# A change to a kernel

A Trainium2 kernel in raw Bass. Each change is traced through the code before it is run; then its result is given, and at the end why.

## The inputs

From the reference program:

~~~python
kernel_name = 'mk_adaln_attn_ffn_d1_seqx_r4_74dc9a'
~~~

The reference program's inputs, by name, type and shape:

~~~text
x: float32 [64, 64, 256]
itok_B_0_15: int32 [64]
itok_B_0_3: int32 [64]
L0_cond_weight: float32 [16, 256, 256]
L0_cond_bias: float32 [16, 256]
L0_attn_Wq: float32 [256, 256]
L0_attn_bq: float32 [256]
L0_attn_Aq: float32 [8, 256]
L0_attn_Bq: float32 [256, 8]
L0_attn_Wk: float32 [256, 256]
L0_attn_bk: float32 [256]
L0_attn_Ak: float32 [8, 256]
L0_attn_Bk: float32 [256, 8]
L0_attn_Wv: float32 [256, 256]
L0_attn_bv: float32 [256]
L0_attn_Av: float32 [8, 256]
L0_attn_Bv: float32 [256, 8]
L0_attn_Wo: float32 [256, 256]
L0_attn_bo: float32 [256]
L0_attn_Ao: float32 [8, 256]
L0_attn_Bo: float32 [256, 8]
L0_attn_rezero: float32 [1]
L0_cond2_lora_A: float32 [4, 16, 256]
L0_cond2_lora_B: float32 [4, 256, 16]
L0_cond2_lang_embed: float32 [4, 256]
L0_ffn_Ws1: float32 [256, 1024]
L0_ffn_bs1: float32 [1024]
L0_ffn_Ws2: float32 [512, 256]
L0_ffn_bs2: float32 [256]
L0_ffn_We1: float32 [12, 256, 1536]
L0_ffn_be1: float32 [12, 1536]
L0_ffn_We2: float32 [12, 768, 256]
L0_ffn_be2: float32 [12, 256]
L0_ffn_Wr: float32 [256, 12]
L0_ffn_br: float32 [12]
~~~

## The kernel

This version passes the check below. Parts that the changes do not touch are left out, as marked.

~~~python
import numpy as np
import concourse.bass as bass
from concourse import mybir
from contextlib import ExitStack
P = 128
B, S, D = 64, 64, 256
H, HD = 16, 16
NCAT, NLANG, RANK, LR = 16, 4, 16, 8
NE, HR, HS = 12, 768, 512
TAU = 1.5
TOK = B * S
NT = TOK // P
KC = D // P
U = 2 * P
NLR = NLANG * RANK
TW = NLR + NLANG + 1
TWP = 72
W_COL, ID_COL = TW, TW + 1
NS = (2 * TOK + NE * (P - 1)) // P
CH = 256
NJ = HR // CH
EW = 2 * HR
E2 = HR // P * D
RING = 6
# ... lines 25 to 38 stand in the diff
            return ctx.enter_context(nc.sbuf_tensor(name, shape, dt))
        def sem(name):
            return ctx.enter_context(nc.semaphore(name))
        x2_dram = nc.dram_tensor("x2_dram", [TOK, D], f32).ap()
        slot_rows = nc.dram_tensor("slot_rows", [NS * P, TWP], f32).ap()
        consts = sb("consts", [P, sum(CONST_COLS.values())])
        col, at = {}, 0
# ... lines 46 to 48 left out
        ident = col["ident"]
        w1m = sb("w1_merged", [P, NE * EW + 2 * HS])
        lrows = sb("token_rows", [P, NT, TWP])
# ... lines 52 to 56 left out
        be2_bc = sb("be2_bc", [P, NE * D])
        stage = sb("stage", [P, NJ * 1024])
        bs2_bc = sb("bs2_bc", [P, D])
        arena = sb("arena", [P, NE * E2 + HS // P * D])
        class Cut:
# ... lines 62 to 64 left out
            def __call__(self, *shape, parts=P):
# ... lines 66 to 70 left out
                assert self.at <= self.flat.shape[1]
                if len(shape) == 1:
                    return ap
                names = "abcde"[:len(shape)]
# ... lines 75 to 86 stand in the diff
        vD = [cut(2, 8, 34) for _ in range(2)]
        probs = cut(1024)
        probsT = cut(8, P)
        onorm = cut(D)
        oT = cut(KC, P)
        x2 = [cut(D) for _ in range(2)]
        x2T = cut(KC, P)
        trow = cut(TWP)
        trowT = cut(P)
# ... lines 96 to 116 stand in the diff
        tok_id = sb("tok_id", [P, NT + 1], i32)
        tri_b = sb("tri_b", [P, P], bf16)
        ones_b = sb("ones_b", [P, P], bf16)
        cut = Cut(be2_bc)
        r_a, r_b, r_m1, r_m2 = [cut(NT, NE) for _ in range(4)]
        r_max1, r_max2, r_s, r_d = [cut(NT) for _ in range(4)]
        r_n, r_tiles, r_end, r_base, r_one = [cut(NE) for _ in range(5)]
        r_et = cut(NS, NE)
# ... lines 125 to 130 stand in the diff
        actT_sb = [cut(2, P) for _ in range(NJ)]
        y_sb = [cut(D) for _ in range(YR)]
        cut = Cut(lrows)
        s_row = [cut(TWP) for _ in range(RING)]
        s_rowT = [cut(P) for _ in range(2)]
        cut = Cut(ltT)
        w1x = [cut(EW, parts=TW) for _ in range(2)]
        gated_be2 = [cut(D) for _ in range(2)]
        cut = Cut(stage)
        sh_g = [cut(U) for _ in range(2)]
        sh_aT = [cut(HS // P, U) for _ in range(2)]
# ... lines 142 to 160 stand in the diff
        d_w2, d_be2, d_scatter, gate_col = sem("d_w2"), sem("d_be2"), sem("d_scatter"), sem("gate_col")
        merge_ps, merge_sb, r_gap, r_exp, r_chosen, r_rank, r_slots, r_gates, r_done = [sem(n) for n in (
            "merge_ps", "merge_sb", "r_gap", "r_exp", "r_chosen", "r_rank", "r_slots", "r_gates", "r_done")]
        d_row = [sem(f"d_row{s}") for s in range(RING)]
        d_add = sem("d_add")
        w1x_ok = [sem(f"w1x_ok{j}") for j in range(NJ)]
        (rowT_ps, rowT_sb, h_ps, g_ok, act_ok, gb_ok, y_ps, y_ok) = [sem(n) for n in (
            "rowT_ps", "rowT_sb", "h_ps", "g_ok", "act_ok", "gb_ok", "y_ps", "y_ok")]
        d_cx = [sem(f"d_cx{s}") for s in range(2)]
        d_out = [sem(f"d_out{s}") for s in range(2)]
# ... lines 171 to 211 stand in the diff
            return ds(e * EW + j * 2 * CH, 2 * CH)
        def copy_first(engine, copy, t, s, j):
            e = engine.value_load(expert_of[0:1, ds(t, 1)], min_val=0, max_val=NE - 1)
            copy(w1x[s % 2][:, j * 2 * CH:(j + 1) * 2 * CH], w1m[0:TW, w1_cols(e, j)]).then_inc(w1x_ok[j], 1)
        n_merge = NE * NJ + HS // CH
# ... lines 217 to 262 stand in the diff
                load_tile(i + 3, False)
# ... lines 264 to 275 stand in the diff
            for i in range(2 * NE + 3, NT + 1):
                store_x2(i - 1, i % 2 == 0)
                if i + 3 < NT:
                    load_tile(i + 3, i % 2 == 0)
            sp.wait_ge(lg_sb, NT)
            sp.wait_ge(kept_t, NT)
# ... lines 282 to 296 stand in the diff
            with sp.Fori(0, NE) as e:
                for v in range(2):
                    store_out(2 * e + v, v)
                load_second(e)
                for v in range(2):
                    sp.wait_ge(d_out[v], 16 * e + 16)
                    load_x2(2 * e + (v + 2), v)
            for u in range(NE, NT // 2):
                for v in range(2):
                    store_out(2 * u + v, v)
                if u < NT // 2 - 1:
                    for v in range(2):
                        sp.wait_ge(d_out[v], 16 * u + 16)
                        load_x2(2 * u + 2 + v, v)
                if u == NT // 2 - 3:
                    sp.wait_ge(r_done, 1)
                    sp.dma_start(be2_bc[:, :], a["L0_ffn_be2"].rearrange("e n -> (e n)").partition_broadcast(P)
                                 ).then_inc(d_be2, 16)
            def load_rows(t, s):
                if not (isinstance(t, int) and t < RING):
                    sp.wait_ge(d_add, 16 * t - 16 * (RING - 1))
                sp.dma_start(s_row[s], slot_rows[ds(t * P, P), :]).then_inc(d_row[s], 16)
            sp.wait_ge(d_scatter, 16 * 2 * NT)
# ... lines 320 to 323 left out
                    load_rows(RING * q + s, s)
            for s in range(NS % RING):
# ... lines 326 to 332 stand in the diff
            nc.gpsimd.memset(ones_b[:, :], 1.0).then_inc(s_zero, 1)
            nc.gpsimd.memset(trow, 1.0).then_inc(s_zero, 1)
            def residual(i, odd):
                s = int(odd)
# ... lines 337 to 343 stand in the diff
                pool.wait_ge(xbo_sb, i + 1)
                nc.gpsimd.tensor_tensor(x_res[s], x_res[s], c_sb, ALU.add).then_inc(xres_sb, 1)
            def keep(i):
                pool.wait_ge(t_sb, i + 1)
                nc.gpsimd.tensor_copy(lrows[:, ds(i, 1), 0:NLR].rearrange("p o n -> p (o n)"),
# ... lines 349 to 374 stand in the diff
                    residual_c(i + 1, not odd)
                keep(i - 1)
            tile_steps(1, True)
            tile_steps(2, False)
            with pool.Fori(0, NE) as e:
                tile_steps(2 * e + 3, True)
                tile_steps(2 * e + 4, False)
            for i in range(2 * NE + 3, NT):
# ... lines 383 to 389 stand in the diff
                nc.gpsimd.tensor_copy(lrows[:, :, W_COL:W_COL + 1].rearrange("p t o -> p (t o)"),
                                      gate[:, k, :]).then_inc(gate_col, 1)
                pool.wait_ge(gate_col, k + 1)
                for i in range(NT):
                    pool.indirect_dma_start(slot_rows, bass.IndirectOffsetOnAxis(slot[:, k, i:i + 1], 0),
                                            lrows[:, i, :], None).then_inc(d_scatter, 16)
                pool.wait_ge(d_scatter, 16 * NT * (k + 1))
            def add_rows(t, s):
# ... lines 398 to 400 left out
                pool.wait_ge(d_dummy, 16)
                pool.indirect_dma_start(out_rows,
                                        bass.IndirectOffsetOnAxis(s_row[s][:, ID_COL:ID_COL + 1].bitcast(u32), 0),
                                        y_sb[t % YR], None, compute_op=ALU.add).then_inc(d_add, 16)
            pool.wait_ge(r_done, 1)
            pool.wait_ge(sh_ps, 4 * (TOK // U))
# ... lines 407 to 414 left out
                add_rows(t, t % RING)
            pool.wait_ge(d_add, 16 * NS)
# ... lines 417 to 444 stand in the diff
            def q_copy(i):
                act.wait_ge(q_ps, i + 1)
# ... lines 447 to 449 left out
                last.then_inc(q_sb, 1)
            def exps(i):
                act.wait_ge(shift_sb, i + 1)
                nc.scalar.activation(probs, probs, ACT.Exp).then_inc(prob_sb, 1)
            def pT_copy(i):
                act.wait_ge(pT_ps, 2 * i + 1)
                copy(probsT[:, 0:4, :].rearrange("p a n -> p (a n)"), ps[:, 0, :]).then_inc(pTa_sb, 1)
            def oT_copy(i):
                act.wait_ge(oT_ps, i + 1)
                copy(oT, ps[:, 7, 0:D].rearrange("p (c n) -> p c n", c=KC)).then_inc(oT_sb, 1)
            def x2T_copy(i):
                act.wait_ge(x2T_ps, i + 1)
                copy(x2T, ps[:, 7, 0:D].rearrange("p (c n) -> p c n", c=KC)).then_inc(x2T_sb, 1)
            def tT_copy(i):
                act.wait_ge(tT_ps, i + 1)
                if not isinstance(i, int) or i > 0:
                    act.wait_ge(kept_tT, i)
                copy(trowT[0:TW, :], ps[0:TW, 7, 0:P]).then_inc(tT_sb, 1)
# ... lines 468 to 474 stand in the diff
                    oT_copy(i - 1)
                if merge_a:
                    merge_copy(*merge_a)
                exps(i)
                if one_more:
                    q_copy(i + 1)
# ... lines 481 to 496 stand in the diff
                tile_steps(1 + j, merge_b=(j, w1m[0:NLR + NLANG, at_col:at_col + 2 * CH]))
            with act.Fori(0, NE) as e:
# ... lines 499 to 517 left out
            def gelus(t, s, more=True):
                for j in range(NJ):
                    act.wait_ge(h_ps, 3 * t + (j + 1))
                    nc.scalar.activation(g_sb[j], ps[:, j, CH:2 * CH], ACT.Gelu).then_inc(g_ok, 1)
# ... lines 522 to 524 left out
            act.wait_ge(sh_ps, 4 * (TOK // U))
# ... lines 526 to 533 left out
        def _(dve):
            links = [0]
            def link(ins):
                links[0] += 1
# ... lines 538 to 544 stand in the diff
            for lang in range(NLANG):
                V.tensor_scalar(lang_hot[:, :, lang], lang_f, float(lang), None, ALU.is_equal)
            dve.wait_ge(s_zero, 3)
            for s in range(2):
                for h in range(2):
                    V.tensor_copy(vD[s][:, :, :, 32 + h],
                                  col["kv"][:, h:h + 1].unsqueeze(2).to_broadcast([P, 2, 8]))
# ... lines 552 to 557 stand in the diff
                dve.wait_ge(d_cb[s], 2 * turn(i, odd))
                if not isinstance(i, int) or i > 0:
                    dve.wait_ge(xres_sb, i)
                V.tensor_tensor(c_sb, ps[:, 5, 0:D], cond_bias[s], ALU.add).then_inc(c_ok, 1)
            def k_spread(i):
                dve.wait_ge(kv_ps, i + 1)
# ... lines 564 to 568 left out
                last.then_inc(k_sb, 1)
            def v_spread(i, odd):
# ... lines 571 to 577 left out
                last.then_inc(v_sb, 1)
            scores = ps[:, 0:4, 0:256].rearrange("p g (h k) -> p g h k", k=S)
            def shift(i):
                dve.wait_ge(s_ps, i + 1)
                V.tensor_reduce(smax.rearrange("p (g h) -> p g h", g=4), scores, AX.X, ALU.max).then_inc(max_sb, 1)
                dve.wait_ge(max_sb, i + 1)
                if not isinstance(i, int) or i > 0:
                    dve.wait_ge(pT_ps, 2 * i)
                V.tensor_tensor(probs.rearrange("p (g h k) -> p g h k", g=4, k=S), scores,
                                smax.rearrange("p (g h) -> p g h", g=4).unsqueeze(3).to_broadcast([P, 4, 4, S]),
                                ALU.subtract).then_inc(shift_sb, 1)
# ... lines 589 to 592 left out
            def normalize(i):
# ... lines 594 to 596 left out
                V.tensor_tensor(onorm.rearrange("p (a h d) -> p a h d", h=2, d=HD),
                                o_acc[:, :, 0:32].rearrange("p a (h d) -> p a h d", h=2),
                                rsum.rearrange("p (a h) -> p a h", h=2).unsqueeze(3).to_broadcast([P, 8, 2, HD]),
                                ALU.mult).then_inc(o_sb, 1)
            def x2_add(i, odd):
                s = int(odd)
                dve.wait_ge(att_ps, i + 1)
                dve.wait_ge(xres_sb, i + 1)
                if not (isinstance(i, int) and i < 2):
                    dve.wait_ge(d_x2[s], turn(i, odd) - 16)
                V.tensor_tensor(x2[s], ps[:, 7, 0:D], x_res[s], ALU.add).then_inc(x2_sb, 1)
            def t_mask(i):
# ... lines 609 to 615 left out
                V.tensor_copy(trow[:, NLR:NLR + NLANG], hot).then_inc(t_sb, 1)
            def logit_copy(i):
                dve.wait_ge(lg_ps, i + 1)
                V.tensor_scalar(logits[:, ds(i, 1), :].rearrange("p o n -> p (o n)"), ps[:, 7, 0:NE], 1.0 / TAU, None,
                                ALU.mult).then_inc(lg_sb, 1)
            def tile_steps(i, odd, first=False):
                one_more, two_more = not isinstance(i, int) or i + 1 < NT, not isinstance(i, int) or i + 2 < NT
                shift(i)
                if one_more:
                    k_spread(i + 1)
                    v_spread(i + 1, not odd)
                if not first:
                    x2_add(i - 1, not odd)
                pT_copy(i)
                if not first:
                    t_mask(i - 1)
                normalize(i)
                if two_more:
                    c_add(i + 2, odd)
# ... lines 635 to 640 stand in the diff
            tile_steps(0, False, first=True)
            tile_steps(1, True)
            tile_steps(2, False)
# ... lines 644 to 663 left out
            def chosen_experts():
                V.tensor_tensor(chosen.rearrange("p (t e) -> p t e", e=NE), r_m1, r_m2, ALU.add).then_inc(r_chosen, 1)
# ... lines 666 to 684 left out
            def gates():
# ... lines 686 to 688 left out
                V.tensor_tensor(gate[:, 1, :], gate[:, 0, :], r_d, ALU.mult).then_inc(r_gates, 1)
            def tile_experts():
# ... lines 691 to 693 left out
                V.tensor_scalar(expert_of[:, :], r_ef[0:1, :], -1.0, None, ALU.add).then_inc(r_done, 1)
            def sh_multiply(u, half):
                for c in range(4):
                    dve.wait_ge(shg_ok, 4 * u + (c + 1))
                    V.tensor_tensor(sh_aT[half][:, c, :], ps[:, 2 * (c % 2), 0:U], sh_g[c % 2],
                                    ALU.mult).then_inc(sha_ok, 1)
            def combine(u, v, half):
                n = 2 * u + v
                dve.wait_ge(d_cx[v], 16 * u + 16)
                V.tensor_tensor(c_x2[v], c_x2[v], bs2_bc[:, :], ALU.add).then_inc(bs2_ok, 1)
                dve.wait_ge(bs2_ok, n + 1)
# ... lines 705 to 710 stand in the diff
            largest(r_a, r_max2, r_m2)
            chosen_experts()
# ... lines 713 to 747 left out
            def rowT_copy(t, s):
                dve.wait_ge(rowT_ps, t + 1)
                V.tensor_copy(s_rowT[s % 2][0:TW, :], ps[0:TW, 7, 0:P]).then_inc(rowT_sb, 1)
            def multiply(n, j):
                dve.wait_ge(g_ok, n + 1)
                V.tensor_tensor(actT_sb[j].rearrange("p c n -> p (c n)"), ps[:, j, 0:CH], g_sb[j],
                                ALU.mult).then_inc(act_ok, 1)
            def gate_bias(t, s):
                e = dve.value_load(expert_of[0:1, ds(t, 1)], min_val=0, max_val=NE - 1)
                V.tensor_scalar(gated_be2[s % 2], be2_bc[:, ds(e * D, D)], s_row[s][:, W_COL:W_COL + 1], None,
                                ALU.mult).then_inc(gb_ok, 1)
            def add_bias(t, s):
# ... lines 760 to 763 left out
                V.scalar_tensor_tensor(out=y_sb[s % YR], in0=ps[:, 3 + s % 2, 0:D],
                                       scalar=s_row[s][:, W_COL:W_COL + 1], in1=gated_be2[s % 2],
                                       op0=ALU.mult, op1=ALU.add).then_inc(y_ok, 1)
# ... lines 767 to 780 left out
            dve.wait_ge(sh_ps, 4 * (TOK // U))
# ... lines 782 to 788 left out
            routed_tiles(NS // RING, last=True)
            add_bias(NS - 1, (NS - 1) % RING)
# ... lines 791 to 836 stand in the diff
                pe.wait_ge(c_ok, i + 1)
                for c in range(KC):
                    last = tr(ps[:, 5, c * P:(c + 1) * P], c_sb[:, c * P:(c + 1) * P], ident)
                last.then_inc(cT_ps, 1)
            def project(i):
                pe.wait_ge(cT_sb, i + 1)
                if not isinstance(i, int) or i > 0:
                    pe.wait_ge(k_sb, i)
                    pe.wait_ge(v_sb, i)
# ... lines 846 to 859 left out
                last.then_inc(kv_ps, 1)
                transposed(0, 5, D).then_inc(q_ps, 1)
            def score(i):
                pe.wait_ge(q_sb, i + 1)
                pe.wait_ge(k_sb, i + 1)
# ... lines 865 to 877 left out
                last.then_inc(s_ps, 1)
# ... lines 879 to 918 left out
            def row_transpose(i):
                pe.wait_ge(t_sb, i + 1)
                tr(ps[0:TW, 7, 0:P], trow[:, 0:TW], ident).then_inc(tT_ps, 1)
            def router(i):
                pe.wait_ge(tT_sb, i + 1)
                mm(ps[:, 7, 0:NE], trowT[0:TW, :], wr[0:TW, :], start=True, stop=True).then_inc(lg_ps, 1)
            def merge(n, j, arrived):
                pe.wait_ge(d_stage[j], arrived)
# ... lines 927 to 932 left out
            def tile_steps(i, odd, first=False, merge_a=None, merge_b=None):
                one_more, two_more = not isinstance(i, int) or i + 1 < NT, not isinstance(i, int) or i + 2 < NT
                score(i)
                if one_more:
                    c_transpose(i + 1)
                if not first:
                    o_transpose(i - 1)
                if merge_a:
                    merge(*merge_a)
                if one_more:
                    project(i + 1)
                if not first:
                    output(i - 1)
# ... lines 946 to 953 stand in the diff
                    low_rank(i - 1)
                attend(i, odd)
                if not first:
                    row_transpose(i - 1)
                if two_more:
# ... lines 959 to 969 stand in the diff
            tile_steps(2, False, merge_b=(1, 1, 32))
            with pe.Fori(0, NE) as e:
                i = 2 * e + 3
                tile_steps(i, True, merge_a=(3 * e + 2, 0, 32 * e + 64), merge_b=(3 * e + 3, 1, 32 * e + 64))
                tile_steps(i + 1, False, merge_b=(3 * e + 4, 2, 32 * e + 32))
            for i in range(2 * NE + 3, NT):
                tile_steps(i, i % 2 == 1)
            o_transpose(NT - 1)
            output(NT - 1)
            x2_transpose(NT - 1, True)
# ... lines 980 to 1000 left out
            def ranks():
# ... lines 1002 to 1007 left out
                mm(ps[:, 7, 0:n], ones_b[:, :], chosen, start=True, stop=True).then_inc(r_rank, 1)
# ... lines 1009 to 1016 left out
            pe.wait_ge(d_w1bias, 16 * len(be1_rows))
# ... lines 1018 to 1031 left out
            def first_layer(t, s, j):
# ... lines 1033 to 1035 left out
                for g in range(2):
                    for c in range(2):
                        at = g * CH + c * P
# ... lines 1039 to 1064 left out
            pe.wait_ge(d_w2, 16 * NE)
# ... lines 1066 to 1074 left out
def shape_constants():
    c = np.zeros((P, sum(CONST_COLS.values())), np.float32)
    at, p = 0, np.arange(P)
    cols = {
        "ident": np.eye(P), "tri": (p[:, None] < p[None, :]),
        "kmask": ((p[:, None] % 32) // HD == np.arange(2)[None, :]),
        "kv": (p[:, None] // S == np.arange(2)[None, :]),
        "count_down": np.broadcast_to(NE - np.arange(NE), (P, NE)),
        "tile_start": np.broadcast_to(P * np.arange(NT), (P, NT)),
        "slot_tile": np.broadcast_to(np.arange(NS), (P, NS)),
    }
    for name, n in CONST_COLS.items():
        c[:, at:at + n] = cols[name]
        at += n
    ali = np.zeros((2, P + H * S), np.float32)
    ali[0, :P] = 1.0
    ali[1, :P] = p % S
    slopes = np.array([0.5 ** (m * 8 + g * 2 + h) for g in range(4) for m in range(2) for h in range(2)])
# ... lines 1093 to 1112 stand in the diff
    out = nc.dram_tensor("out_0_dram", (TOK + P, D), mybir.dt.float32, kind="ExternalOutput").ap()
    adaln_attn_moe(nc, args, out)
    r = run_bass_kernel_spmd(nc, [arrays], core_ids=[0])
    return r.results[0]["out_0_dram"][:TOK].reshape(B, S, D)
~~~

## The check

Each version is built for the chip and then run in the instruction-level simulator with its race detector on. The run must end, and the outputs must be finite and agree with the reference within bounds. A version can fail by a data race, a semaphore race, a deadlock, NaN or inf, wrong values, a read of memory that it has not written, or a refusal by the build. The simulator fills memory that was never written with NaN and refuses most reads of bytes that still belong to an earlier tile.

## Change 1, to the kernel above

~~~diff
--- before.py
+++ after.py
@@ -25,14 +25,14 @@
 YR = 3
 NEG = -3.0e38
 CONST_COLS = dict(ident=P, tri=P, kmask=2, kv=2, count_down=NE, tile_start=NT, slot_tile=NS)
+SMALL_COLS = dict(wr_raw=KC * NE, bq=KC, bk=KC, rz=1, wr=NE)
+ALI = P + H * S
 def adaln_attn_moe(nc, args, out):
     f32, bf16, i32, u32 = mybir.dt.float32, mybir.dt.bfloat16, mybir.dt.int32, mybir.dt.uint32
     ALU, ACT, AX = mybir.AluOpType, mybir.ActivationFunctionType, mybir.AxisListType
     ds = bass.ds
     a = args
-    x_rows = a["x"].rearrange("b s d -> (b s) d")
     out_rows = out
-    cond_w_dram = a["L0_cond_weight"].rearrange("k (c p) n -> k p c n", p=P)
     ctx = ExitStack()
     with ctx:
         def sb(name, shape, dt=f32):
@@ -75,12 +75,12 @@
                 dims = {k: v for k, v in zip(names, shape)}
                 return ap.rearrange(f"p ({' '.join(names)}) -> p {' '.join(names)}", **dims)
         cut = Cut(arena)
-        x_in = [cut(D) for _ in range(2)]
+        x_in = [cut(2 * D) for _ in range(2)]
+        xT = [x_in[s][:, D:2 * D].rearrange("p (c n) -> p c n", c=KC) for s in range(2)]
         x_res = [cut(D) for _ in range(2)]
         cond_bias = [cut(D) for _ in range(2)]
         c_sb = cut(D)
         cond_w = [cut(2, KC, D) for _ in range(2)]
-        xT = cut(KC, P)
         cT = cut(KC, P)
         qT = cut(KC, P)
         kD = cut(KC, 2, P)
@@ -96,21 +96,21 @@
         smax = cut(H)
         rsum = cut(H)
         wm = [cut(KC, D) for _ in range(4)]
-        w_raw = [cut(KC, D) for _ in range(4)]
-        a_raw = [cut(D, parts=LR) for _ in range(4)]
-        b_raw = [cut(KC, LR) for _ in range(4)]
-        bT = cut(4, D, parts=LR)
-        lora_a = cut(D, parts=NLR)
+        low_a = cut(4, D, parts=LR)
+        low_b = cut(4, D, parts=LR)
         aT = cut(KC, NLR)
-        bq_col, bk_col, bq_quarter, rz = cut(KC), cut(KC), cut(KC), cut(1)
+        small = cut(sum(SMALL_COLS.values()))
+        wr_raw = small[:, 0:KC * NE].rearrange("p (c n) -> p c n", c=KC)
+        bq_col, bk_col = small[:, KC * NE:KC * NE + KC], small[:, KC * NE + KC:KC * NE + 2 * KC]
+        rz = small[:, KC * NE + 2 * KC:KC * NE + 2 * KC + 1]
+        wr = small[:, KC * NE + 2 * KC + 1:]
+        bq_quarter = cut(KC)
         bv_half = cut(P)
         bo_bc, bo_rz = cut(D), cut(D)
-        wr_raw = cut(KC, NE)
-        wr = cut(NE)
         lang_f = cut(NT)
         lang_hot = cut(NT, NLANG)
-        ali_f = cut(P + H * S, parts=2)
-        ali = cut((P + H * S) // 2, parts=2).bitcast(bf16)
+        ali_f = cut(ALI, parts=2)
+        ali = cut(ALI // 2, parts=2).bitcast(bf16)
         ba = sb("ba", [P, KC, NLR + NLANG])
         cat_i = sb("cat_i", [1, B], i32)
         lang_i = sb("lang_i", [P, NT], i32)
@@ -125,6 +125,8 @@
         r_cmp = r_et.rearrange("p t e -> p (t e)")[:, 0:NE * NT].rearrange("p (e t) -> p e t", e=NE)
         r_ef = cut(NS)
         chosen = cut(NT * NE // 2).bitcast(bf16)
+        zero_row = be2_bc[:, 0:TWP]
+        zero_out = be2_bc[:, TWP:TWP + D]
         stage_w = [stage[:, j * 1024:(j + 1) * 1024].rearrange("p (c n) -> p c n", c=KC) for j in range(NJ)]
         cut = Cut(stage)
         g_sb = [cut(CH) for _ in range(NJ)]
@@ -142,19 +144,19 @@
         c_x2 = [cut(D) for _ in range(2)]
         ws2 = arena[:, NE * E2:].rearrange("p (k n) -> p k n", n=D)
         ps = ctx.enter_context(nc.psum_tensor("ps", [P, 8, 512], f32))
-        d_setup, d_w1bias, d_zero = sem("d_setup"), sem("d_w1bias"), sem("d_zero")
+        d_cat, d_first, d_wT, d_w1bias, d_zero = [sem(n) for n in ("d_cat", "d_first", "d_wT", "d_w1bias", "d_zero")]
         d_x = [sem(f"d_x{s}") for s in range(2)]
         d_cw = [sem(f"d_cw{s}") for s in range(2)]
         d_cb = [sem(f"d_cb{s}") for s in range(2)]
         d_x2 = [sem(f"d_x2{s}") for s in range(2)]
-        s_const, s_hot, s_sp1, s_sp1c, s_bT, s_mrg, s_mrgc = [sem(n) for n in (
-            "s_const", "s_hot", "s_sp1", "s_sp1c", "s_bT", "s_mrg", "s_mrgc")]
-        s_zero, s_id = sem("s_zero"), sem("s_id")
+        s_const, s_hot, s_sp1, s_sp1c, s_mrg, s_mrgc = [sem(n) for n in (
+            "s_const", "s_hot", "s_sp1", "s_sp1c", "s_mrg", "s_mrgc")]
+        s_zero, s_id, s_pad = sem("s_zero"), sem("s_id"), sem("s_pad")
         chain = sem("chain")
-        (xT_ps, xT_sb, c_ps, c_ok, cT_ps, cT_sb, xbo_sb, xres_sb, q_ps, q_sb, kv_ps, k_sb, v_sb, s_ps, max_sb, shift_sb,
+        (c_ps, c_ok, cT_ps, cT_sb, xbo_sb, xres_sb, q_ps, q_sb, kv_ps, k_sb, v_sb, s_ps, max_sb, shift_sb,
          prob_sb, pT_ps, pTa_sb, pTv_sb, o_ps, rsum_sb, o_sb, oT_ps, oT_sb, att_ps, x2_sb, x2T_ps, x2T_sb,
          t_ps, t_sb, tT_ps, tT_sb, lg_ps, lg_sb, kept_t, kept_tT) = [sem(n) for n in (
-             "xT_ps xT_sb c_ps c_ok cT_ps cT_sb xbo_sb xres_sb q_ps q_sb kv_ps k_sb v_sb s_ps max_sb shift_sb "
+             "c_ps c_ok cT_ps cT_sb xbo_sb xres_sb q_ps q_sb kv_ps k_sb v_sb s_ps max_sb shift_sb "
              "prob_sb pT_ps pTa_sb pTv_sb o_ps rsum_sb o_sb oT_ps oT_sb att_ps x2_sb x2T_ps x2T_sb "
              "t_ps t_sb tT_ps tT_sb lg_ps lg_sb kept_t kept_tT").split()]
         d_stage = [sem(f"d_stage{j}") for j in range(NJ)]
@@ -171,41 +173,16 @@
         d_dummy, d_ws2 = sem("d_dummy"), sem("d_ws2")
         sh_ps, shg_ok, sha_ok, shy_ps, bs2_ok, comb_ok = [sem(n) for n in (
             "sh_ps", "shg_ok", "sha_ok", "shy_ps", "bs2_ok", "comb_ok")]
-        names = "qkvo"
-        loads = [(consts[:, :], a["consts"]), (ali_f, a["alibi"])]
-        for n, c in enumerate(names):
-            loads += [(w_raw[n], a[f"L0_attn_W{c}"].rearrange("(m p) n -> p m n", p=P)),
-                      (a_raw[n], a[f"L0_attn_A{c}"]),
-                      (b_raw[n], a[f"L0_attn_B{c}"].rearrange("(m p) n -> p m n", p=P))]
-        loads += [
-            (lora_a, a["L0_cond2_lora_A"].rearrange("l r d -> (l r) d")),
-            (cat_i[:, :], a["itok_B_0_15"].unsqueeze(0)),
-            (bq_col, a["L0_attn_bq"].rearrange("(m p) -> p m", p=P)),
-            (bk_col, a["L0_attn_bk"].rearrange("(m p) -> p m", p=P)),
-            (rz, a["L0_attn_rezero"].partition_broadcast(P)),
-            (bo_bc, a["L0_attn_bo"].partition_broadcast(P)),
-            (bs2_bc[:, :], a["L0_ffn_bs2"].partition_broadcast(P)),
-            (wr_raw, a["L0_ffn_Wr"].rearrange("(c p) n -> p c n", p=P)),
-            (wr[TW - 1:TW, :], a["L0_ffn_br"].unsqueeze(0)),
-        ]
-        for c in range(KC):
-            loads.append((ba[:, c, NLR:NLR + NLANG],
-                          a["L0_cond2_lang_embed"][:, c * P:(c + 1) * P].rearrange("l p -> p l")))
-            for lang in range(NLANG):
-                loads.append((ba[:, c, lang * RANK:(lang + 1) * RANK],
-                              a["L0_cond2_lora_B"][lang, c * P:(c + 1) * P, :]))
-        for h in range(2):
-            loads.append((bv_half[h * S:(h + 1) * S, :].rearrange("p (h d) -> p h d", d=HD),
-                          a["L0_attn_bv"].rearrange("(h two d) -> two h d", two=2, d=HD)[h].partition_broadcast(S)))
-            loads.append((lang_i[h * S:(h + 1) * S, :],
-                          a["itok_B_0_3"].rearrange("(t two) -> two t", two=2)[h].partition_broadcast(S)))
-        ALL_SETUP = 16 * len(loads)
-        be1_rows = [(w1m[TW - 1:TW, 0:NE * EW].rearrange("p (e j g n) -> p g e j n", e=NE, j=NJ, g=2)[:, g],
-                     a["L0_ffn_be1"][:, g * HR:(g + 1) * HR].rearrange("e (j n) -> e j n", j=NJ).unsqueeze(0))
-                    for g in range(2)]
-        be1_rows += [(w1m[TW - 1:TW, NE * EW:].rearrange("p (j g n) -> p g j n", j=HS // CH, g=2)[:, g],
-                      a["L0_ffn_bs1"][g * HS:(g + 1) * HS].rearrange("(j n) -> j n", n=CH).unsqueeze(0))
-                     for g in range(2)]
+        first_loads = [
+            (consts[:, :], a["consts"]), (small, a["small"]), (ali_f, a["alibi"]),
+            (aT.rearrange("p c n -> p (c n)"), a["lora_aT"]), (ba[:, :, :].rearrange("p c n -> p (c n)"), a["lora_ba"]),
+            (lang_i[:, :], a["lang_of"]), (bv_half, a["bv_half"]), (bo_bc, a["bo_rows"])]
+        weight_loads = [
+            (low_a.rearrange("r n d -> r (n d)"), a["low_a"]), (low_b.rearrange("r n d -> r (n d)"), a["low_b"]),
+            (bs2_bc[:, :], a["bs2_rows"])]
+        weight_loads += [(wm[n].rearrange("p c n -> p (c n)"), a["wT"][n]) for n in range(4)]
+        ALL_FIRST, ALL_WEIGHTS = 16 * len(first_loads), 16 * len(weight_loads)
+        be1_rows = [(w1m[TW - 1:TW, :], a["be1_row"].unsqueeze(0))]
         def turn(i, odd):
             return 8 * i + (8 if odd else 16)
         def w1_cols(e, j):
@@ -217,46 +194,45 @@
         block = ctx.enter_context(nc.Block())
         @block.sync
         def _(sp):
-            for dst, src in loads[0::2]:
-                with nc.allow_non_contiguous_dma(reason="a few hundred words of biases, embeddings and ids"):
-                    sp.dma_start(dst, src).then_inc(d_setup, 16)
+            sp.dma_start(cat_i[:, :], a["itok_B_0_15"].unsqueeze(0)).then_inc(d_cat, 16)
+            for dst, src in weight_loads[0:2]:
+                sp.dma_start(dst, src).then_inc(d_wT, 16)
             def load_first(j, src):
-                for c in range(KC):
-                    sp.dma_start(stage_w[j][:, c, :].rearrange("p (g n) -> p g n", g=2),
-                                 src[c * P:(c + 1) * P].rearrange("p (g n) -> p g n", g=2)[
-                                     :, :, j * CH:(j + 1) * CH]).then_inc(d_stage[j], 16)
-            def first_of(e):
-                return a["L0_ffn_We1"][ds(e, 1), :, :].rearrange("o d n -> (o d) n")
-            for j in range(HS // CH):
-                load_first(j, a["L0_ffn_Ws1"])
-            for dst, src in be1_rows:
-                sp.dma_start(dst, src).then_inc(d_w1bias, 16)
-            sp.wait_ge(d_setup, ALL_SETUP)
+                sp.dma_start(stage_w[j].rearrange("p c n -> p (c n)"), src).then_inc(d_stage[j], 16)
+            def first_of(e, j):
+                return a["we1"][ds(e, 1), j, :, :].rearrange("o p n -> (o p) n")
+            sp.wait_ge(d_cat, 16)
             def load_tile(i, odd):
                 s = int(odd)
                 if not (isinstance(i, int) and i < 2):
                     sp.wait_ge(xbo_sb, i - 1)
                     sp.wait_ge(c_ok, i - 1)
-                sp.dma_start(x_in[s], x_rows[ds(i * P, P), :]).then_inc(d_x[s], 16)
+                sp.dma_start(x_in[s], a["x_both"][ds(i, 1), :, :].rearrange("o p n -> (o p) n")).then_inc(d_x[s], 16)
                 for b in range(2):
                     cat = sp.value_load(cat_i[0:1, ds(i * 2 + b, 1)], min_val=0, max_val=NCAT - 1)
-                    sp.dma_start(cond_w[s][:, b], cond_w_dram[ds(cat, 1), :, :, :].rearrange(
-                        "o p c n -> p (o c) n")).then_inc(d_cw[s], 16)
+                    sp.dma_start(cond_w[s][:, b].rearrange("p c n -> p (c n)"), a["cond_w"][ds(cat, 1), :, :].rearrange(
+                        "o p n -> (o p) n")).then_inc(d_cw[s], 16)
                     sp.dma_start(cond_bias[s][b * S:(b + 1) * S, :], a["L0_cond_bias"][ds(cat, 1), :].rearrange(
                         "o n -> (o n)").partition_broadcast(S)).then_inc(d_cb[s], 16)
             def store_x2(i, odd):
                 sp.wait_ge(x2_sb, i + 1)
                 sp.dma_start(x2_dram[ds(i * P, P), :], x2[int(odd)]).then_inc(d_x2[int(odd)], 16)
             load_tile(0, False)
+            for dst, src in weight_loads[2:]:
+                sp.dma_start(dst, src).then_inc(d_wT, 16)
             load_tile(1, True)
+            for j in range(HS // CH):
+                load_first(j, a["ws1"][j])
+            for dst, src in be1_rows:
+                sp.dma_start(dst, src).then_inc(d_w1bias, 16)
             load_tile(2, False)
-            load_first(2, first_of(0))
+            load_first(2, first_of(0, 2))
             load_tile(3, True)
             for i in range(1, 3):
                 store_x2(i - 1, i == 2)
                 load_tile(i + 3, i == 2)
                 sp.wait_ge(merge_ps, i)
-                load_first(i - 1, first_of(0))
+                load_first(i - 1, first_of(0, i - 1))
             def two_steps(e, more):
                 i = 2 * e + 3
                 store_x2(i - 1, False)
@@ -264,12 +240,12 @@
                 if more:
                     for j in (0, 1):
                         sp.wait_ge(merge_ps, 3 * e + (j + 3))
-                        load_first(j, first_of(e + 1))
+                        load_first(j, first_of(e + 1, j))
                 store_x2(i, True)
                 load_tile(i + 4, True)
                 if more:
                     sp.wait_ge(merge_ps, 3 * e + 5)
-                    load_first(2, first_of(e + 1))
+                    load_first(2, first_of(e + 1, 2))
             with sp.Fori(0, NE - 1) as e:
                 two_steps(e, True)
             two_steps(NE - 1, False)
@@ -282,15 +258,15 @@
             sp.wait_ge(kept_tT, NT)
             for s in range(2):
                 sp.wait_ge(d_x2[s], 16 * NT // 2)
-            sp.dma_start(ws2, a["L0_ffn_Ws2"].rearrange("(k p) n -> p k n", p=P)).then_inc(d_ws2, 16)
+            sp.dma_start(ws2.rearrange("p k n -> p (k n)"), a["ws2"]).then_inc(d_ws2, 16)
             def load_x2(n, v):
                 sp.dma_start(c_x2[v], x2_dram[ds(n * P, P), :]).then_inc(d_cx[v], 16)
             def store_out(n, v):
                 sp.wait_ge(comb_ok, n + 1)
                 sp.dma_start(out_rows[ds(n * P, P), :], c_x2[v]).then_inc(d_out[v], 16)
             def load_second(e):
-                src = a["L0_ffn_We2"][ds(e, 1), :, :].rearrange("o (k p) n -> p (o k) n", p=P)
-                sp.dma_start(arena[:, ds(e * E2, E2)].rearrange("p (k n) -> p k n", n=D), src).then_inc(d_w2, 16)
+                sp.dma_start(arena[:, ds(e * E2, E2)], a["we2"][ds(e, 1), :, :].rearrange("o p n -> (o p) n")
+                             ).then_inc(d_w2, 16)
             sp.wait_ge(merge_ps, n_merge)
             for v in range(2):
                 load_x2(v, v)
@@ -326,7 +302,6 @@
                 load_rows(NS - NS % RING + s, s)
         @block.gpsimd
         def _(pool):
-            zeros = lrows[:, 0, :]
             nc.gpsimd.memset(lrows[:, :, :], 0.0).then_inc(s_zero, 1)
             for s in range(2):
                 nc.gpsimd.memset(vD[s], 0.0).then_inc(s_zero, 1)
@@ -337,7 +312,7 @@
                 pool.wait_ge(d_x[s], turn(i, odd))
                 if not (isinstance(i, int) and i < 2):
                     pool.wait_ge(x2_sb, i - 1)
-                nc.gpsimd.tensor_tensor(x_res[s], x_in[s], bo_rz, ALU.add).then_inc(xbo_sb, 1)
+                nc.gpsimd.tensor_tensor(x_res[s], x_in[s][:, 0:D], bo_rz, ALU.add).then_inc(xbo_sb, 1)
             def residual_c(i, odd):
                 s = int(odd)
                 pool.wait_ge(c_ok, i + 1)
@@ -349,26 +324,25 @@
                                       trow[:, 0:NLR]).then_inc(kept_t, 1)
                 pool.wait_ge(tT_sb, i + 1)
                 nc.gpsimd.tensor_copy(ltT[0:TW, ds(i * P, P)], trowT[0:TW, :]).then_inc(kept_tT, 1)
+            nc.gpsimd.memset(be2_bc[:, 0:TWP + D], 0.0).then_inc(s_pad, 1)
+            nc.gpsimd.iota(tok_id[:, :], pattern=[[P, NT + 1]], base=0, channel_multiplier=1).then_inc(s_id, 1)
+            pool.wait_ge(s_zero, 1)
+            pool.wait_ge(s_id, 1)
+            pool.wait_ge(s_pad, 1)
+            nc.gpsimd.tensor_copy(zero_row[:, ID_COL:ID_COL + 1].bitcast(i32), tok_id[:, NT:NT + 1]).then_inc(s_pad, 1)
+            nc.gpsimd.tensor_copy(lrows[:, :, ID_COL:ID_COL + 1].rearrange("p t o -> p (t o)").bitcast(i32),
+                                  tok_id[:, 0:NT]).then_inc(s_id, 1)
+            nc.gpsimd.memset(lrows[:, :, TW - 1:TW], 1.0).then_inc(s_id, 1)
             pool.wait_ge(s_hot, 1)
+            nc.gpsimd.tensor_copy(lrows[:, :, NLR:NLR + NLANG], lang_hot).then_inc(s_id, 1)
             residual(0, False)
             residual(1, True)
             residual_c(0, False)
             residual_c(1, True)
-            pool.wait_ge(s_zero, 1)
-            nc.gpsimd.iota(tok_id[:, :], pattern=[[P, NT + 1]], base=0, channel_multiplier=1).then_inc(s_id, 1)
-            pool.wait_ge(s_id, 1)
-            nc.gpsimd.tensor_copy(lrows[:, 0, ID_COL:ID_COL + 1].bitcast(i32), tok_id[:, NT:NT + 1]).then_inc(s_id, 1)
-            pool.wait_ge(s_id, 2)
+            pool.wait_ge(s_pad, 2)
             pool.dma_start(slot_rows.rearrange("(t p) n -> p t n", p=P),
-                           zeros.unsqueeze(1).to_broadcast([P, NS, TWP])).then_inc(d_zero, 16)
-            pool.dma_start(out_rows[TOK:TOK + P, :], lrows[:, :, :].rearrange("p t n -> p (t n)")[:, TWP:TWP + D]
-                           ).then_inc(d_dummy, 16)
-            pool.wait_ge(d_zero, 16)
-            pool.wait_ge(d_dummy, 16)
-            nc.gpsimd.tensor_copy(lrows[:, :, ID_COL:ID_COL + 1].rearrange("p t o -> p (t o)").bitcast(i32),
-                                  tok_id[:, 0:NT]).then_inc(s_id, 1)
-            nc.gpsimd.memset(lrows[:, :, TW - 1:TW], 1.0).then_inc(s_id, 1)
-            nc.gpsimd.tensor_copy(lrows[:, :, NLR:NLR + NLANG], lang_hot).then_inc(s_id, 1)
+                           zero_row.unsqueeze(1).to_broadcast([P, NS, TWP])).then_inc(d_zero, 16)
+            pool.dma_start(out_rows[TOK:TOK + P, :], zero_out).then_inc(d_dummy, 16)
             def tile_steps(i, odd, last=False):
                 if not last:
                     residual(i + 1, not odd)
@@ -383,7 +357,8 @@
                 tile_steps(i, i % 2 == 1, last=(i == NT - 1))
             keep(NT - 1)
             pool.wait_ge(kept_t, NT)
-            pool.wait_ge(s_id, 5)
+            pool.wait_ge(s_id, 4)
+            pool.wait_ge(d_zero, 16)
             pool.wait_ge(r_gates, 1)
             for k in range(2):
                 pool.wait_ge(r_slots, k + 1)
@@ -417,28 +392,14 @@
         @block.scalar
         def _(act):
             copy = nc.scalar.copy
-            for dst, src in loads[1::2]:
-                with nc.allow_non_contiguous_dma(reason="a few hundred words of biases, embeddings and ids"):
-                    act.dma_start(dst, src).then_inc(d_setup, 16)
+            for dst, src in first_loads:
+                act.dma_start(dst, src).then_inc(d_first, 16)
             def merge_copy(n, dst):
                 act.wait_ge(merge_ps, n + 1)
                 copy(dst, ps[0:NLR + NLANG, 6, :]).then_inc(merge_sb, 1)
             act.wait_ge(s_sp1, 1)
-            copy(aT, ps[:, 0, 0:KC * NLR].rearrange("p (c n) -> p c n", c=KC))
-            copy(wr[0:NLR + NLANG, :], ps[0:NLR + NLANG, 0, 256:256 + NE]).then_inc(s_sp1c, 1)
-            act.wait_ge(s_sp1, 2)
-            nc.scalar.mul(bT, ps[0:LR, 2:4, :].rearrange("p t (n m) -> p (t n) m", m=D), 1.0 / LR).then_inc(s_bT, 1)
-            for n in range(4):
-                act.wait_ge(s_mrg, n + 1)
-                src = ps[:, n, :].rearrange("p (c n) -> p c n", c=KC)
-                if n < 3:
-                    copy(wm[n], src).then_inc(s_mrgc, 1)
-                else:
-                    nc.scalar.activation(wm[n], src, ACT.Copy, scale=rz).then_inc(s_mrgc, 1)
+            copy(wr[0:NLR + NLANG, :], ps[0:NLR + NLANG, 6, 0:NE]).then_inc(s_sp1c, 1)
             act.wait_ge(s_hot, 1)
-            def xT_copy(i):
-                act.wait_ge(xT_ps, i + 1)
-                copy(xT, ps[:, 5, 0:D].rearrange("p (c n) -> p c n", c=KC)).then_inc(xT_sb, 1)
             def cT_copy(i):
                 act.wait_ge(cT_ps, i + 1)
                 copy(cT, ps[:, 5, 0:D].rearrange("p (c n) -> p c n", c=KC)).then_inc(cT_sb, 1)
@@ -468,7 +429,7 @@
             def expert_cols(e, j):
                 return 3 * e + (2 + j), w1m[0:NLR + NLANG, w1_cols(e, j)]
             def tile_steps(i, first=False, merge_a=None, merge_b=None):
-                one_more, two_more = not isinstance(i, int) or i + 1 < NT, not isinstance(i, int) or i + 2 < NT
+                one_more = not isinstance(i, int) or i + 1 < NT
                 if one_more:
                     cT_copy(i + 1)
                 if not first:
@@ -481,16 +442,12 @@
                 pT_copy(i)
                 if not first:
                     x2T_copy(i - 1)
-                if two_more:
-                    xT_copy(i + 2)
                 if merge_b:
                     merge_copy(*merge_b)
                 if not first:
                     tT_copy(i - 1)
-            xT_copy(0)
             cT_copy(0)
             q_copy(0)
-            xT_copy(1)
             tile_steps(0, first=True)
             for j in range(HS // CH):
                 at_col = NE * EW + j * 2 * CH
@@ -538,7 +495,7 @@
                 ins.then_inc(chain, 1)
                 dve.wait_ge(chain, links[0])
             V = nc.vector
-            dve.wait_ge(d_setup, ALL_SETUP)
+            dve.wait_ge(d_first, ALL_FIRST)
             V.tensor_copy(ali, ali_f).then_inc(s_const, 1)
             V.tensor_copy(tri_b[:, :], col["tri"]).then_inc(s_const, 1)
             link(V.tensor_copy(lang_f, lang_i[:, :]))
@@ -552,6 +509,17 @@
             V.tensor_scalar(bq_quarter, bq_col, 0.25, None, ALU.mult)
             V.tensor_scalar(bo_rz, bo_bc, rz, None, ALU.mult).then_inc(s_hot, 1)
             dve.wait_ge(s_hot, 1)
+            def low_rank_weight(n):
+                dve.wait_ge(s_mrg, n + 1)
+                dve.wait_ge(d_wT, ALL_WEIGHTS)
+                flat = wm[n].rearrange("p c n -> p (c n)")
+                ins = V.scalar_tensor_tensor(out=flat, in0=ps[:, n, :], scalar=1.0 / LR, in1=flat,
+                                             op0=ALU.mult, op1=ALU.add)
+                if n < 3:
+                    ins.then_inc(s_mrgc, 1)
+                else:
+                    link(ins)
+                    V.tensor_scalar(flat, flat, rz, None, ALU.mult).then_inc(s_mrgc, 1)
             def c_add(i, odd):
                 s = int(odd)
                 dve.wait_ge(c_ps, i + 1)
@@ -635,6 +603,8 @@
                 if not first:
                     logit_copy(i - 1)
             c_add(0, False)
+            for n in range(4):
+                low_rank_weight(n)
             k_spread(0)
             v_spread(0, False)
             c_add(1, True)
@@ -705,6 +675,8 @@
                 dve.wait_ge(shy_ps, n + 1)
                 V.tensor_tensor(c_x2[v], c_x2[v], ps[:, 4 + v, half * D:(half + 1) * D], ALU.add).then_inc(comb_ok, 1)
             dve.wait_ge(lg_sb, NT)
+            dve.wait_ge(d_zero, 16)
+            dve.wait_ge(d_dummy, 16)
             largest(logits[:, :, :], r_max1, r_m1)
             sh_multiply(0, 0)
             without_first()
@@ -791,46 +763,27 @@
         @block.tensor
         def _(pe):
             mm, tr = nc.tensor.matmul, nc.tensor.transpose
-            pe.wait_ge(d_setup, ALL_SETUP)
-            pe.wait_ge(s_const, 2)
-            for c in range(KC):
-                tr(ps[:, 0, c * NLR:(c + 1) * NLR], lora_a[:, c * P:(c + 1) * P], ident[0:NLR, 0:NLR])
-            for c in range(KC):
-                last = mm(ps[0:NLR + NLANG, 0, 256:256 + NE], ba[:, c, :], wr_raw[:, c, :], start=(c == 0),
-                          stop=(c == KC - 1))
-            last.then_inc(s_sp1, 1)
-            for n in range(4):
-                for m in range(KC):
-                    last = mm(ps[0:LR, 2 + n // 2, (n % 2) * D + m * P:(n % 2) * D + (m + 1) * P], b_raw[n][:, m, :],
-                              ident, start=True, stop=True)
-            last.then_inc(s_sp1, 1)
-            pe.wait_ge(s_bT, 1)
-            pe.wait_ge(s_sp1c, 1)
-            for n in range(4):
-                for k in range(KC):
-                    mm(ps[:, n, k * D:(k + 1) * D], a_raw[n][:, k * P:(k + 1) * P], bT[:, n, :],
-                       start=True, stop=False)
-                    for m in range(KC):
-                        last = mm(ps[:, n, k * D + m * P:k * D + (m + 1) * P],
-                                  w_raw[n][:, m, k * P:(k + 1) * P], ident, start=False, stop=(m == KC - 1))
-                last.then_inc(s_mrg, 1)
-            pe.wait_ge(s_mrgc, 4)
-            pe.wait_ge(s_zero, 4)
-            def x_transpose(i, odd):
+            def setup_products():
+                pe.wait_ge(d_first, ALL_FIRST)
+                for c in range(KC):
+                    last = mm(ps[0:NLR + NLANG, 6, 0:NE], ba[:, c, :], wr_raw[:, c, :], start=(c == 0),
+                              stop=(c == KC - 1))
+                last.then_inc(s_sp1, 1)
+                pe.wait_ge(d_wT, ALL_WEIGHTS)
+                for n in range(4):
+                    for k in range(KC):
+                        last = mm(ps[:, n, k * D:(k + 1) * D], low_a[:, n, k * P:(k + 1) * P], low_b[:, n, :],
+                                  start=True, stop=True)
+                    last.then_inc(s_mrg, 1)
+            def condition(i, odd):
                 s = int(odd)
                 pe.wait_ge(d_x[s], turn(i, odd))
+                pe.wait_ge(d_cw[s], 2 * turn(i, odd))
                 if not isinstance(i, int) or i > 0:
                     pe.wait_ge(q_sb, i)
-                for c in range(KC):
-                    last = tr(ps[:, 5, c * P:(c + 1) * P], x_in[s][:, c * P:(c + 1) * P], ident)
-                last.then_inc(xT_ps, 1)
-            def condition(i, odd):
-                s = int(odd)
-                pe.wait_ge(d_cw[s], 2 * turn(i, odd))
-                pe.wait_ge(xT_sb, i + 1)
                 for b in range(2):
                     for k in range(KC):
-                        last = mm(ps[b * S:(b + 1) * S, 5, 0:D], xT[:, k, b * S:(b + 1) * S],
+                        last = mm(ps[b * S:(b + 1) * S, 5, 0:D], xT[s][:, k, b * S:(b + 1) * S],
                                   cond_w[s][:, b, k, :], start=(k == 0), stop=(k == KC - 1))
                 last.then_inc(c_ps, 1)
             def c_transpose(i):
@@ -946,8 +899,6 @@
                 prob_transpose(i)
                 if not first:
                     x2_transpose(i - 1, not odd)
-                if two_more:
-                    x_transpose(i + 2, odd)
                 if merge_b:
                     merge(*merge_b)
                 if not first:
@@ -959,11 +910,13 @@
                     condition(i + 2, odd)
                 if not first:
                     router(i - 1)
-            x_transpose(0, False)
             condition(0, False)
+            setup_products()
             c_transpose(0)
+            pe.wait_ge(s_mrgc, 4)
+            pe.wait_ge(s_sp1c, 1)
+            pe.wait_ge(s_zero, 4)
             project(0)
-            x_transpose(1, True)
             condition(1, True)
             tile_steps(0, False, first=True)
             tile_steps(1, True, merge_b=(0, 0, 32))
@@ -1093,20 +1046,55 @@
     ali[0, P:] = (slopes[:, None] * np.arange(S)[None, :]).reshape(-1)
     ali[1, P:] = np.repeat(-slopes, S)
     return c, ali
-_INS = ['x', 'itok_B_0_15', 'itok_B_0_3', 'L0_cond_weight', 'L0_cond_bias', 'L0_attn_Wq', 'L0_attn_bq', 'L0_attn_Aq',
-        'L0_attn_Bq', 'L0_attn_Wk', 'L0_attn_bk', 'L0_attn_Ak', 'L0_attn_Bk', 'L0_attn_Wv', 'L0_attn_bv',
-        'L0_attn_Av', 'L0_attn_Bv', 'L0_attn_Wo', 'L0_attn_bo', 'L0_attn_Ao', 'L0_attn_Bo', 'L0_attn_rezero',
-        'L0_cond2_lora_A', 'L0_cond2_lora_B', 'L0_cond2_lang_embed', 'L0_ffn_Ws1', 'L0_ffn_bs1', 'L0_ffn_Ws2',
-        'L0_ffn_bs2', 'L0_ffn_We1', 'L0_ffn_be1', 'L0_ffn_We2', 'L0_ffn_be2', 'L0_ffn_Wr', 'L0_ffn_br']
+def layouts(inputs):
+    g = {k: np.asarray(v) for k, v in inputs.items()}
+    x = g["x"].reshape(NT, P, D)
+    xT = x.transpose(0, 2, 1).reshape(NT, KC, P, P).transpose(0, 2, 1, 3).reshape(NT, P, KC * P)
+    def by_k(w):
+        return w.reshape(KC, P, -1).transpose(1, 0, 2).reshape(P, -1)
+    small = np.zeros((P, sum(SMALL_COLS.values())), np.float32)
+    at = {}
+    pos = 0
+    for name, n in SMALL_COLS.items():
+        at[name] = slice(pos, pos + n)
+        pos += n
+    small[:, at["wr_raw"]] = by_k(g["L0_ffn_Wr"])
+    small[:, at["bq"]] = g["L0_attn_bq"].reshape(KC, P).T
+    small[:, at["bk"]] = g["L0_attn_bk"].reshape(KC, P).T
+    small[:, at["rz"]] = g["L0_attn_rezero"][0]
+    small[TW - 1, at["wr"]] = g["L0_ffn_br"]
+    ba = np.concatenate([g["L0_cond2_lora_B"].transpose(1, 0, 2).reshape(D, NLR), g["L0_cond2_lang_embed"].T], axis=1)
+    bv = g["L0_attn_bv"].reshape(H // 2, 2, HD).transpose(1, 0, 2).reshape(2, 1, P)
+    be1 = g["L0_ffn_be1"].reshape(NE, 2, NJ, CH).transpose(0, 2, 1, 3).reshape(-1)
+    bs1 = g["L0_ffn_bs1"].reshape(2, HS // CH, CH).transpose(1, 0, 2).reshape(-1)
+    we1 = g["L0_ffn_We1"].reshape(NE, KC, P, 2, NJ, CH).transpose(0, 4, 2, 1, 3, 5).reshape(NE, NJ, P, -1)
+    ws1 = g["L0_ffn_Ws1"].reshape(KC, P, 2, HS // CH, CH).transpose(3, 1, 0, 2, 4).reshape(HS // CH, P, -1)
+    return {
+        "x_both": np.concatenate([x, xT], axis=2), "small": small,
+        "itok_B_0_15": g["itok_B_0_15"],
+        "lang_of": np.repeat(g["itok_B_0_3"].reshape(NT, 2).T, S, axis=0),
+        "cond_w": g["L0_cond_weight"].reshape(NCAT, KC, P, D).transpose(0, 2, 1, 3).reshape(NCAT, P, -1),
+        "L0_cond_bias": g["L0_cond_bias"],
+        "wT": np.stack([by_k(g[f"L0_attn_W{c}"].T) for c in "qkvo"]),
+        "low_a": np.concatenate([g[f"L0_attn_A{c}"] for c in "qkvo"], axis=1),
+        "low_b": np.concatenate([g[f"L0_attn_B{c}"].T for c in "qkvo"], axis=1),
+        "lora_aT": by_k(g["L0_cond2_lora_A"].reshape(NLR, D).T), "lora_ba": by_k(ba),
+        "bv_half": np.repeat(bv, S, axis=1).reshape(P, P),
+        "bo_rows": np.broadcast_to(g["L0_attn_bo"], (P, D)), "bs2_rows": np.broadcast_to(g["L0_ffn_bs2"], (P, D)),
+        "be1_row": np.concatenate([be1, bs1]), "we1": we1, "ws1": ws1,
+        "we2": g["L0_ffn_We2"].reshape(NE, HR // P, P, D).transpose(0, 2, 1, 3).reshape(NE, P, -1),
+        "ws2": g["L0_ffn_Ws2"].reshape(HS // P, P, D).transpose(1, 0, 2).reshape(P, -1),
+        "L0_ffn_be2": g["L0_ffn_be2"],
+    }
 def kernel(**inputs):
     import concourse.bacc as bacc
     from concourse.bass_utils import run_bass_kernel_spmd
     nc = bacc.Bacc("TRN2", target_bir_lowering=False, num_devices=1)
-    consts, alibi = shape_constants()
-    given = {name: np.ascontiguousarray(inputs[name]) for name in _INS}
-    given["consts"], given["alibi"] = consts, alibi
+    given = layouts(inputs)
+    given["consts"], given["alibi"] = shape_constants()
     arrays, args = {}, {}
     for name, arr in given.items():
+        arr = np.ascontiguousarray(arr)
         arrays[f"in_{name}_dram"] = arr
         args[name] = nc.dram_tensor(f"in_{name}_dram", arr.shape, mybir.dt.from_np(arr.dtype),
                                     kind="ExternalInput").ap()
~~~

### Trace

1. The diff, in order.
 - Constants: `SMALL_COLS`, `ALI`; the row views of x and cond_weight go.
 - Arena: `x_in` grows to 2*D with `xT[s]` inside it; the raw weight tiles go; `low_a`, `low_b`, `small` and its views come in.
 - `zero_row`, `zero_out` alias `be2_bc[:, 0:328]`.
 - Semaphores `d_cat`, `d_first`, `d_wT`, `s_pad` are new; `d_setup`, `s_bT`, `xT_ps`, `xT_sb` go.
 - Load lists: eight on the scalar queue, seven on sync, one `be1_rows`.
 - Sync: `load_first` becomes one DMA on `d_stage[j]`; `first_of(e, j)`; the x, cond_w, ws2 and we2 loads read host layouts.
 - Pool: zero rows in `be2_bc`; `s_id` totals 4; `d_zero` is waited on late.
 - Scalar: only the `wr` copy (bank 6) stays of the setup; `xT_copy` goes.
 - Vector: `low_rank_weight` on banks 0-3; waits on `d_zero` and `d_dummy` before the router.
 - Tensor: `setup_products`; `condition` takes over the waits of `x_transpose`.
 - Host: `layouts`.

2. Arena views. Does `small` hold each view at the right column? wr_raw 24 columns, bq 24:26, bk 26:28, rz 28:29, wr 29:41; `SMALL_COLS` sums to 24+2+2+1+12 = 41. The DMA fills all 128 rows, row 68 of wr with the bias. The scalar engine overwrites rows 0 to 67 after `s_sp1`, which the tensor engine raises only after `d_first` is full. The router reads wr after `pe.wait_ge(s_sp1c, 1)`. Ordered and written.

3. `x_in` reuse. Load of tile i waits `xbo_sb` and `c_ok` at i-1. For i = 2: `c_ok` >= 1 means c_add(0) ran, which needed `c_ps` 1, so condition(0) had read `xT[0]`; `xbo_sb` >= 1 means the pool read the x half. A middle tile, i = 10, needs 9, meaning tile 8. Closed.

4. Bank 5 without the x transposes. condition(i) waits `q_sb` >= i, so q of tile i-1 has been copied out. condition(1) follows project(0) and needs `q_sb` 1, raised by `q_copy(0)`. No cycle there. `c_sb` is rewritten after `c_ps` i+1, which follows c_transpose(i-1) in tensor order, and the Trainium skill's TensorE page states that matmuls complete in program order. The transpose is a matmul. Closed.

5. Setup weights. `low_rank_weight(n)` waits `s_mrg` n+1 and all of `d_wT` (7 x 16 = 112). It reads bank n from PSUM and `wm[n]` from SBUF, one PSUM tensor input, fp32 out to SBUF. For n = 3 `link` puts a wait between the in-place write and its reread. The tensor engine waits `s_mrgc` 4 before project(0). condition(0) and c_transpose(0) touch bank 5 only, so banks 0-3 are not contested. The product for n uses partitions 0:16 of both operands. Closed.

6. Pool zero rows. `s_pad`: memset 1, copy 2; the copy waits 1 and the DMA waits 2. `s_id`: iota 1, id copy 2, memset 3, language copy 4; the wait is 4. The vector engine waits for `d_zero` and `d_dummy` before its first `largest`, the printed start of router work over `be2_bc`. The scatter waits `d_zero`. Closed on the printed lines.

7. DMA counts that the code compares. `d_cw`: two DMAs per tile, 32, against `2 * turn` = 32 for tiles 0 and 1. `d_cb`: the same. `d_w1bias`: one DMA, 16, against `16 * len(be1_rows)` = 16. `d_w2`: one per expert, 16*NE. These agree.

8. `d_stage`. Is the count per load still what the merges wait for? Before, `for c in range(KC)` issued two DMAs, 32 per load. Now `sp.dma_start(stage_w[j].rearrange(...), src).then_inc(d_stage[j], 16)` gives 16 per load. The waiter is `pe.wait_ge(d_stage[j], arrived)`. Its arguments are `merge_b=(0, 0, 32)` for tile 1, which the diff shows as an unchanged context line, and `merge_b=(1, 1, 32)` for tile 2; inside the loop they are `32 * e + 64` and `32 * e + 32`. All are still in steps of 32.

9. By hand. Sync issues `load_first(0, a["ws1"][0])`: `d_stage[0]` = 16. `load_first(1, ...)`: `d_stage[1]` = 16. `load_first(2, first_of(0, 2))`: `d_stage[2]` = 16. Next, at i = 1, it stores x2 of tile 0, loads tile 4, then runs `sp.wait_ge(merge_ps, 1)` before `load_first(0, first_of(0, 0))`, the load that would bring `d_stage[0]` to 32.
 The tensor engine in tile_steps(1) reaches merge(0, 0, 32) and waits for `d_stage[0]` >= 32 with 16 there. Merge 0 is the first merge, so `merge_ps` stays 0.

10. Can anything else raise `d_stage[0]`? The printed load sites of slot 0 are the ws1 load and those behind `merge_ps` waits. `store_x2(0)` and `load_tile(4)` come before that wait; even if load_tile(4) waits for `c_ok` 3, which c_add(2) in tile 0's steps can supply, sync ends at `merge_ps` 1 or earlier. The tensor engine stops for good, then the scalar engine at `merge_ps` 1, and the vector engine and pool starve behind them.

11. Host layouts. we1 becomes (e, j, p, c, g, n), matching `p (c n)` with n = (g n); be1 becomes (e, j, g, n), matching `w1_cols`; ws1 matches too. x_both is 2*D = 512 columns. Nothing there precedes the stall.

12. Forecast: the other changes close by their waits. The mismatch of 16 per load against thresholds of 32 makes a two-way wait between sync (`merge_ps` >= 1) and tensor (`d_stage[0]` >= 32) on every schedule, in tile 1. A hang is expected first.

Verdict before the run: it deadlocks (chance of passing: 3 in 100).

### Result

The version deadlocked.

~~~text
DeadlockException: Deadlock detected!
simulate(): machine quiescent with 37 timeline(s) still parked — deadlock:
  core 0 I-269: parked on SemWait { wait: SyncWait { sync_type: semaphore, id: 165, ant_name: Some("merge_ps"), wait_mode: sem_ge_imm, wait_value: Some(1), wait_reg: None }, receive_overhead_ns: 0 }
  core 0 I-3170: parked on SemWait { wait: SyncWait { sync_type: semaphore, id: 165, ant_name: Some("merge_ps"), wait_mode: sem_ge_imm, wait_value: Some(1), wait_reg: None }, receive_overhead_ns: 8 }
  core 0 I-3646: parked on SemWait { wait: SyncWait { sync_type: semaphore, id: 150, ant_name: Some("t_ps"), wait_mode: sem_ge_imm, wait_value: Some(1), wait_reg: None }, receive_overhead_ns: 7 }
[cut]
~~~

## Trying a fix

Steps 8 to 10 found it: two lines show `merge_ps` short of 1, the printed waiters being sync and the scalar engine; `t_ps` 1 is likely the vector engine's. The cut tail likely holds tensor's `d_stage[0]` wait. All five thresholds need steps of 16.

~~~diff
--- before.py
+++ after.py
@@ -920,10 +920,10 @@
             condition(1, True)
             tile_steps(0, False, first=True)
-            tile_steps(1, True, merge_b=(0, 0, 32))
-            tile_steps(2, False, merge_b=(1, 1, 32))
+            tile_steps(1, True, merge_b=(0, 0, 16))
+            tile_steps(2, False, merge_b=(1, 1, 16))
             with pe.Fori(0, NE) as e:
                 i = 2 * e + 3
-                tile_steps(i, True, merge_a=(3 * e + 2, 0, 32 * e + 64), merge_b=(3 * e + 3, 1, 32 * e + 64))
-                tile_steps(i + 1, False, merge_b=(3 * e + 4, 2, 32 * e + 32))
+                tile_steps(i, True, merge_a=(3 * e + 2, 0, 16 * e + 32), merge_b=(3 * e + 3, 1, 16 * e + 32))
+                tile_steps(i + 1, False, merge_b=(3 * e + 4, 2, 16 * e + 16))
             for i in range(2 * NE + 3, NT):
                 tile_steps(i, i % 2 == 1)
~~~

Slots 0 and 1 hold 16 after the shared weights and 16 * e + 32 after expert e; slot 2 holds 16 * e + 16. Each refill waits for the `merge_ps` count of its slot's previous merge, so no threshold is met early. No space changes. The remaining risk is a fault the stall hid, in the late router, the expert layouts or a left-out line; the printed counts and layouts agree, so passing is likely. Chance of passing: 86 in 100.

The patched version passed the check.

The run confirms that the thresholds in steps of 16 end the deadlock and that no second fault showed in the check; the patched version was not run on a chip. The patch cures the fault: each merge still waits for its full load, and the single-DMA loads stay, so nothing is given up. The five new thresholds were tested together only. Splitting the `stage_w[j]` load into two DMAs again would restore 32 per load as well (not run), at the cost of that part of the change.

## Why change 1 failed

The deciding rule is the code's arithmetic: a wait can pass only if increments that do not themselves depend on it reach its count. Before the change, `for c in range(KC)` supplied a full step per load, so loads and thresholds agreed. A chip would hang too: the threshold cannot be reached there either, and the Trainium skill's debugging page lists unsatisfiable semaphore waits as a cause of hangs (not run).

The trace in hindsight. The forecast was right, and by the real cause. Steps 8 and 9 decided it. Two details are false. Step 5 puts the low-rank product on partitions 0:16 of both operands, but `low_a` and `low_b` are cut with `parts=LR` and LR is 8, so it uses partitions 0:8. Step 11's "Nothing there precedes the stall" is false as worded: the loads of `x_both`, `ws1` and `be1_row` are issued before it, though none of their layouts causes it. The forecast rested on neither detail. The claim in step 9 that `merge_ps` stays 0 rests partly on left-out lines of `merge`, since the increment is not printed; the message confirms it. Step 10 left two places open for sync, "at `merge_ps` 1 or earlier"; the message has two timelines at that wait, one of them likely sync. Steps 2 to 7 and 11 closed the other changes, and the patched version, which alters only the thresholds, supports those closures under the check, apart from the partition count. Step 6 relied on the printed part of the router work only.

To carry over. When a change alters how many DMAs make up a load, add up the increments that the loads ahead of each wait supply, 16 per DMA here, and compare the sum with every threshold on that semaphore, including thresholds passed as call arguments on another engine in lines that the diff leaves unchanged.
